# A change to a kernel

A Trainium2 kernel in Tile. Each change is traced through the code before it is run; then its result is given, and at the end why.

## The kernel

This version passes the check below.

~~~python
import math
from contextlib import ExitStack
import concourse.bass as bass
import concourse.tile as tile
from concourse import mybir
from concourse.masks import make_identity
from concourse._compat import with_exitstack
F32 = mybir.dt.float32
U32 = mybir.dt.uint32
BF16 = mybir.dt.bfloat16
AF = mybir.ActivationFunctionType
ALU = mybir.AluOpType
AX = mybir.AxisListType
PSUM = bass.MemoryType.PSUM
DRAM = bass.MemoryType.DRAM
P = 128
B, C, T = 32, 128, 1024
NT = T // P
NH0, CH = 8, 64
DH0 = C // NH0
NCH = T // CH
NEG = -1000000000.0
EPS = 1e-05
NH1, NKV, HD = 32, 8, 32
KV = NKV * HD
R = 16
LORA = 2.0
KN = 30
KR = 32
TINY = 1e-20
LOWEST = -3.4028234663852886e38
CT = 2 * NT
NCK = B * NT // CT
CW = CT * KN
HALF_PI = math.pi / 2.0
def bcast(ap, axis, n):
    v = ap.unsqueeze(axis)
    shape = list(v.shape)
    shape[axis] = n
    return v.to_broadcast(shape)
@with_exitstack
def stacked_xattn_kernel(ctx: ExitStack, tc: tile.TileContext, io: dict, out: bass.AP):
    nc = tc.nc
    V, S, PE = nc.vector, nc.scalar, nc.tensor
    const = ctx.enter_context(tc.tile_pool(name="const", bufs=1))
    dram1 = ctx.enter_context(tc.tile_pool(name="dram1", bufs=1, space=DRAM))
    ident = const.tile([P, P], F32, name="ident")
    make_identity(nc, ident)
    mean_ones = const.tile([P, P], F32, name="mean_ones")
    V.memset(mean_ones, 1.0 / P)
    eps_t = const.tile([P, 1], F32, name="eps_t")
    V.memset(eps_t, EPS)
    NG = P // 4
    hl_d = dram1.tile([P, B, 2, NT * NG], BF16, name="hl_d")
    hi_d = dram1.tile([B * NT, KR, P], BF16, name="hi_d")
    quad = const.tile([P, 1], F32, name="quad")
    for q in range(4):
        V.memset(quad[32 * q : 32 * q + 32, :], 8.0 * q)
    att_d = dram1.tile([P, B * NT * KR], F32, name="att_d")
    x3_d = dram1.tile([P, B * NT * C], F32, name="x3_d")
    with ExitStack() as st:
        l3 = st.enter_context(tc.tile_pool(name="l3", bufs=1))
        kw = st.enter_context(tc.tile_pool(name="kw", bufs=2))
        kv_ = st.enter_context(tc.tile_pool(name="kv", bufs=3))
        w1p = st.enter_context(tc.tile_pool(name="w1p", bufs=1))
        pd_ps = st.enter_context(tc.tile_pool(name="pd_ps", bufs=2, space=PSUM))
        sm_ps = st.enter_context(tc.tile_pool(name="sm_ps", bufs=1, space=PSUM))
        g_ps = st.enter_context(tc.tile_pool(name="g_ps", bufs=1, space=PSUM))
        neg_one = l3.tile([P, 1], F32, name="neg_one")
        V.memset(neg_one, -1.0)
        neg_half = l3.tile([P, P], F32, name="neg_half")
        V.memset(neg_half, -0.5)
        co = l3.tile([P, B * NT * KN, 3], F32, name="co")
        cent = l3.tile([P, B * NT, 3], F32, name="cent")
        nc.sync.dma_start(cent, io["pts"].rearrange("(t p) i -> p t i", p=P))
        def small(name, n):
            t = l3.tile([P, n], F32, name=name)
            nc.sync.dma_start(t, io[name].partition_broadcast(P))
            return t
        W1, g1, b1 = small("W1", 36), small("g1", 6), small("b1", 6)
        W2, g2, b2 = small("W2", 18), small("g2", 3), small("b2", 3)
        W3, g3, b3 = small("W3", 3), small("g3", 1), small("b3", 1)
        u1 = l3.tile([P, 6, 3], F32, name="u1")
        ub = l3.tile([P, 6], F32, name="ub")
        W1v = W1.rearrange("p (j i) -> p j i", i=6)
        V.tensor_reduce(ub, W1v[:, :, 3:6], AX.X, ALU.add)
        V.tensor_scalar(ub, ub, 1.0 / 3.0, None, ALU.mult)
        V.tensor_tensor(u1, W1v[:, :, 0:3], W1v[:, :, 3:6], ALU.add)
        V.tensor_tensor(u1, u1, bcast(ub, 2, 3), ALU.subtract)
        ctab = l3.tile([P, 3, B, 3, NT], BF16, name="ctab")
        rest = l3.tile([P, B, 3, NT], F32, name="rest")
        V.tensor_copy(rest, cent.rearrange("p (b l) i -> p b i l", l=NT))
        for i in range(3):
            V.tensor_copy(ctab[:, i], rest)
            if i < 2:
                V.tensor_tensor(rest, rest, ctab[:, i], ALU.subtract)
        iota_p = l3.tile([P, 1], F32, name="iota_p")
        nc.gpsimd.iota(iota_p, pattern=[[0, 1]], base=0, channel_multiplier=1,
                       allow_small_or_imprecise_dtypes=True)
        iota_l = l3.tile([P, NT], F32, name="iota_l")
        nc.gpsimd.iota(iota_l, pattern=[[1, NT]], base=0, channel_multiplier=0,
                       allow_small_or_imprecise_dtypes=True)
        st1 = l3.tile([P, 6, NCK, 6], F32, name="st1")
        st2 = l3.tile([P, 3, NCK, 6], F32, name="st2")
        st3 = l3.tile([P, 1, NCK, 6], F32, name="st3")
        def work(tag):
            return w1p.tile([P, CW], F32, name=tag, tag=tag, bufs=2 if tag in "hqtw" else 1)
        def knn(b):
            p = kw.tile([P, T], F32, name="p")
            nc.sync.dma_start(p, io["ctx"][b])
            sq = kw.tile([P, T], F32, name="sq")
            S.activation(sq, p, AF.Square)
            xx_ps = sm_ps.tile([P, NT], F32, name="xx_ps")
            for t in range(NT):
                PE.matmul(xx_ps[:, t : t + 1], sq[:, t * P : t * P + P], neg_one, start=True, stop=True)
            idx = kw.tile([P, NT, KR], U32, name="idx")
            nxx = kw.tile([P, NT], F32, name="nxx")
            S.copy(nxx, xx_ps)
            for t in range(NT):
                pd = pd_ps.tile([P, T], F32, name="pd")
                for h in range(2):
                    s = slice(512 * h, 512 * h + 512)
                    PE.matmul(pd[:, s], p[:, t * P : t * P + P], p[:, s], start=True, stop=False)
                    PE.matmul(pd[:, s], neg_half, sq[:, s], start=False, stop=True)
                v = kv_.tile([P, T], F32, name="v")
                S.activation(v, pd, AF.Identity, bias=nxx[:, t : t + 1], scale=2.0)
                top = kv_.tile([P, 8], F32, name="top")
                for r in range(KR // 8):
                    ix = idx[:, t, 8 * r : 8 * r + 8]
                    V.max(top, v)
                    V.max_index(ix, top, v)
                    if r < KR // 8 - 1:
                        V.match_replace(v, top, v, LOWEST)
            n = slice(b * NT, (b + 1) * NT)
            ixt = kw.tile([P, NT, NG], U32, name="ixt")
            V.transpose(ixt.rearrange("p t g -> p (t g)"), idx.rearrange("p t k -> p (t k)"))
            u = kw.tile([P, NT, NG], U32, name="u")
            V.tensor_scalar(u, ixt, P - 1, None, ALU.bitwise_and)
            hl = kw.tile([P, 2, NT, NG], BF16, name="hl")
            V.tensor_copy(hl[:, 0], u)
            for q in range(4):
                h = slice(q * NG, q * NG + NG)
                nc.sync.dma_start(hi_d[n, :, h].rearrange("t k g -> k t g"), hl[h, 0])
            V.tensor_scalar(u, ixt, 7, None, ALU.logical_shift_right)
            V.tensor_scalar(hl[:, 1], u, quad, None, ALU.add)
            nc.sync.dma_start(hl_d[:, b], hl.rearrange("p e t g -> p e (t g)"))
            V.tensor_scalar(idx, idx, 7, None, ALU.logical_shift_right)
            lof = kw.tile([P, NT * KR], BF16, name="lof")
            V.tensor_copy(lof, idx.rearrange("p t k -> p (t k)"))
            el = kw.tile([P, NT * KR, NT], BF16, name="el", bufs=1)
            V.tensor_tensor(el, bcast(iota_l, 1, NT * KR), bcast(lof, 2, NT), ALU.is_equal)
            for t in range(NT):
                oh = kv_.tile([P, KN, P], BF16, name="oh", bufs=2)
                nc.sync.dma_start(
                    oh.rearrange("p k n -> p (k n)"),
                    hi_d[b * NT + t, 0:KN, :].rearrange("k n -> (k n)").partition_broadcast(P),
                )
                V.tensor_scalar(oh, oh, iota_p, None, ALU.is_equal)
                gps = g_ps.tile([P, 2, 512], F32, name="gps")
                for k in range(KN):
                    c0 = k % (KN // 2) * 3 * NT
                    for i in range(3):
                        PE.matmul(
                            gps[:, k // (KN // 2), c0 : c0 + 3 * NT],
                            oh[:, k, :],
                            ctab[:, i, b].rearrange("p i l -> p (i l)"),
                            start=(i == 0),
                            stop=(i == 2),
                        )
                sel = kv_.tile([P, KN, 3, NT], F32, name="sel", bufs=2)
                for h in range(2):
                    ks = slice(h * (KN // 2), (h + 1) * (KN // 2))
                    V.tensor_tensor(
                        sel[:, ks],
                        gps[:, h, 0 : 12 * KN].rearrange("p (k i l) -> p k i l", i=3, l=NT),
                        bcast(el[:, t * KR + ks.start : t * KR + ks.stop, :], 2, 3),
                        ALU.mult,
                    )
                V.tensor_reduce(co[:, (b * NT + t) * KN : (b * NT + t + 1) * KN, :], sel, AX.X, ALU.add)
        def atan2(dst, y, x, signed_x):
            ay, q, t = work("ay"), work("q"), work("t")
            S.activation(ay, y, AF.Abs)
            if signed_x:
                ax = work("ax")
                S.activation(ax, x, AF.Abs)
            else:
                ax = x
            V.tensor_tensor(q, ax, ay, ALU.max)
            V.reciprocal(q, q)
            V.tensor_tensor(t, ax, ay, ALU.min)
            V.tensor_tensor(q, q, t, ALU.mult)
            S.activation(q, q, AF.Arctan)
            V.tensor_tensor(t, ay, ax, ALU.is_gt)
            V.tensor_scalar(t, t, -2.0, None, ALU.mult)
            V.scalar_tensor_tensor(q, t, 1.0, q, ALU.add, ALU.mult)
            V.scalar_tensor_tensor(q, t, -HALF_PI / 2.0, q, ALU.mult, ALU.add)
            if signed_x:
                V.tensor_scalar(t, x, 0.0, -2.0, ALU.is_lt, ALU.mult)
                V.scalar_tensor_tensor(q, t, 1.0, q, ALU.add, ALU.mult)
                V.scalar_tensor_tensor(q, t, -HALF_PI, q, ALU.mult, ALU.add)
            V.tensor_scalar(t, y, 0.0, -2.0, ALU.is_lt, ALU.mult)
            V.scalar_tensor_tensor(dst, t, 1.0, q, ALU.add, ALU.mult)
        def sph(c):
            cols = slice(c * CW, c * CW + CW)
            cc = co[:, cols, :]
            rel = []
            for i in range(3):
                d = work(f"r{i}")
                V.tensor_tensor(
                    d.rearrange("p (t k) -> p t k", k=KN),
                    cc[:, :, i].rearrange("p (t k) -> p t k", k=KN),
                    bcast(cent[:, c * CT : c * CT + CT, i], 2, KN),
                    ALU.subtract,
                )
                rel.append(d)
            xr, yr, zr = rel
            s2, r2, w = work("s2"), work("rr"), work("w")
            S.activation(s2, xr, AF.Square)
            S.activation(w, yr, AF.Square)
            V.tensor_tensor(s2, s2, w, ALU.add)
            S.activation(w, zr, AF.Square)
            V.tensor_tensor(r2, s2, w, ALU.add)
            sxy = work("sxy")
            V.tensor_scalar(sxy, s2, TINY, None, ALU.max)
            S.activation(sxy, sxy, AF.Sqrt)
            V.tensor_scalar(w, r2, TINY, None, ALU.max)
            S.activation(cc[:, :, 0], w, AF.Sqrt)
            for y, x, q2 in ((zr, sxy, r2), (yr, xr, s2)):
                V.scalar_tensor_tensor(y, q2, TINY, y, ALU.is_ge, ALU.mult)
                V.scalar_tensor_tensor(x, q2, TINY, x, ALU.is_ge, ALU.mult)
                V.scalar_tensor_tensor(x, q2, TINY, x, ALU.is_lt, ALU.add)
            atan2(cc[:, :, 1], zr, sxy, False)
            atan2(cc[:, :, 2], yr, xr, True)
            for j in range(6):
                h = work("h")
                S.activation(h, cc[:, :, 0], AF.Copy, scale=u1[:, j, 0:1])
                for i in (1, 2):
                    V.scalar_tensor_tensor(h, cc[:, :, i], u1[:, j, i : i + 1], h, ALU.mult, ALU.add)
                V.bn_stats(st1[:, j, c, :], h)
        def bn_coefs(name, stats, n, g, bb):
            mv = l3.tile([P, n, 2], F32, name=f"mv_{name}")
            for j in range(n):
                V.bn_aggr(mv[:, j, :], stats[:, j, :, :].rearrange("p c s -> p (c s)"))
            mps = sm_ps.tile([P, 2 * n], F32, name=f"mps_{name}", tag="mps")
            mu = l3.tile([P, n], F32, name=f"mu_{name}")
            d = l3.tile([P, n], F32, name=f"d_{name}")
            a = l3.tile([P, n], F32, name=f"a_{name}")
            cst = l3.tile([P, n], F32, name=f"c_{name}")
            V.tensor_copy(d, mv[:, :, 0])
            PE.matmul(mps[:, 0:n], mean_ones, d, start=True, stop=True)
            V.tensor_copy(mu, mps[:, 0:n])
            V.tensor_tensor(d, d, mu, ALU.subtract)
            V.tensor_tensor(d, d, d, ALU.mult)
            V.tensor_tensor(d, d, mv[:, :, 1], ALU.add)
            PE.matmul(mps[:, n : 2 * n], mean_ones, d, start=True, stop=True)
            S.activation(a, mps[:, n : 2 * n], AF.Sqrt, bias=eps_t)
            V.reciprocal(a, a)
            V.tensor_tensor(a, a, g, ALU.mult)
            V.tensor_tensor(cst, mu, a, ALU.mult)
            V.tensor_tensor(cst, bb, cst, ALU.subtract)
            return a, cst
        def lrelu(dst, z):
            V.scalar_tensor_tensor(dst, z, 0.2, z, ALU.mult, ALU.max)
        for c in range(NCK):
            for b in (2 * c, 2 * c + 1):
                knn(b)
            if c:
                sph(c - 1)
        sph(NCK - 1)
        a1, c1 = bn_coefs("1", st1, 6, g1, b1)
        ua = l3.tile([P, 6, 3], F32, name="ua")
        V.tensor_tensor(ua, u1, bcast(a1, 2, 3), ALU.mult)
        for c in range(NCK):
            cc = co[:, c * CW : c * CW + CW, :]
            acc = [work(f"r{i}") for i in range(3)]
            for j in range(6):
                z = work("h")
                S.activation(z, cc[:, :, 0], AF.Identity, scale=ua[:, j, 0:1], bias=c1[:, j : j + 1])
                for i in (1, 2):
                    V.scalar_tensor_tensor(z, cc[:, :, i], ua[:, j, i : i + 1], z, ALU.mult, ALU.add)
                y = work("q")
                lrelu(y, z)
                for i in range(3):
                    wij = W2[:, 6 * i + j : 6 * i + j + 1]
                    if j == 0:
                        S.activation(acc[i], y, AF.Copy, scale=wij)
                    else:
                        dst = cc[:, :, i] if j == 5 else acc[i]
                        V.scalar_tensor_tensor(dst, y, wij, acc[i], ALU.mult, ALU.add)
            for i in range(3):
                V.bn_stats(st2[:, i, c, :], cc[:, :, i])
        a2, c2 = bn_coefs("2", st2, 3, g2, b2)
        for c in range(NCK):
            cc = co[:, c * CW : c * CW + CW, :]
            acc = work("r0")
            for i in range(3):
                z = work("h")
                S.activation(z, cc[:, :, i], AF.Identity, scale=a2[:, i : i + 1], bias=c2[:, i : i + 1])
                y = work("q")
                lrelu(y, z)
                if i == 0:
                    S.activation(acc, y, AF.Copy, scale=W3[:, 0:1])
                else:
                    dst = cc[:, :, 0] if i == 2 else acc
                    V.scalar_tensor_tensor(dst, y, W3[:, i : i + 1], acc, ALU.mult, ALU.add)
            V.bn_stats(st3[:, 0, c, :], cc[:, :, 0])
        a3, c3 = bn_coefs("3", st3, 1, g3, b3)
        for c in range(NCK):
            cc = co[:, c * CW : c * CW + CW, :]
            z, y = work("h"), work("q")
            S.activation(z, cc[:, :, 0], AF.Identity, scale=a3, bias=c3)
            lrelu(y, z)
            yv = y.rearrange("p (t k) -> p t k", k=KN)
            mx = kw.tile([P, CT], F32, name="mx3")
            V.tensor_reduce(mx, yv, AX.X, ALU.max)
            V.tensor_tensor(yv, yv, bcast(mx, 2, KN), ALU.subtract)
            S.activation(y, y, AF.Exp)
            sm = kw.tile([P, CT], F32, name="sm3")
            V.tensor_reduce(sm, yv, AX.X, ALU.add)
            V.reciprocal(sm, sm)
            yp = kw.tile([P, CT, KR], F32, name="yp")
            V.memset(yp[:, :, KN:KR], 0.0)
            V.tensor_tensor(yp[:, :, 0:KN], yv, bcast(sm, 2, KN), ALU.mult)
            nc.sync.dma_start(att_d[:, c * CT * KR : (c + 1) * CT * KR], yp.rearrange("p t k -> p (t k)"))
    lay = ExitStack()
    wts = lay.enter_context(tc.tile_pool(name="wts", bufs=1))
    ins = lay.enter_context(tc.tile_pool(name="ins", bufs=2))
    act = lay.enter_context(tc.tile_pool(name="act", bufs=5))
    wk = lay.enter_context(tc.tile_pool(name="wk", bufs=2))
    tn = lay.enter_context(tc.tile_pool(name="tn", bufs=4))
    mm_ps = lay.enter_context(tc.tile_pool(name="mm_ps", bufs=2, space=PSUM))
    sc_ps = lay.enter_context(tc.tile_pool(name="sc_ps", bufs=2, space=PSUM))
    tr_ps = lay.enter_context(tc.tile_pool(name="tr_ps", bufs=2, space=PSUM))
    o_ps = lay.enter_context(tc.tile_pool(name="o_ps", bufs=2, space=PSUM))
    hmask = wts.tile([P, NH0], F32, name="hmask")
    V.tensor_reduce(hmask, ident.rearrange("p (h d) -> p h d", d=DH0), AX.X, ALU.add)
    vmask = wts.tile([P, C], F32, name="vmask")
    vm = wts.tile([P, 2], F32, name="vm")
    V.tensor_reduce(vm, ident.rearrange("p (h k) -> p h k", k=CH), AX.X, ALU.add)
    V.tensor_copy(
        vmask.rearrange("p (g h d) -> p g h d", h=2, d=DH0),
        bcast(bcast(vm, 1, NH0 // 2), 3, DH0),
    )
    lw = {}
    for L in (0, 2):
        wi = wts.tile([P, 3 * C], F32, name=f"wi{L}")
        nc.sync.dma_start(wi, io[f"WiT{L}"])
        wo = wts.tile([P, C], F32, name=f"wo{L}")
        nc.sync.dma_start(wo, io[f"WoT{L}"])
        bi = wts.tile([P, 3], F32, name=f"bi{L}")
        nc.sync.dma_start(bi, io[f"bi{L}"])
        bo = wts.tile([P, 1], F32, name=f"bo{L}")
        nc.sync.dma_start(bo, io[f"bo{L}"])
        lw[L] = (wi, wo, bi, bo)
    NKB = T // P
    wq = wts.tile([P, NKB, T], F32, name="wq")
    nc.sync.dma_start(wq, io["Wq"].rearrange("(k p) n -> p k n", p=P))
    wkk = wts.tile([P, NKB, KV], F32, name="wkk")
    nc.sync.dma_start(wkk, io["Wk"].rearrange("(k p) n -> p k n", p=P))
    wv = wts.tile([P, NKB, KV], F32, name="wv")
    nc.sync.dma_start(wv, io["Wv"].rearrange("(k p) n -> p k n", p=P))
    wo1 = wts.tile([P, NKB, T], F32, name="wo1")
    nc.sync.dma_start(wo1, io["Wo"].rearrange("(k p) n -> p k n", p=P))
    for nm, w, n in (("q", wq, T), ("k", wkk, KV), ("v", wv, KV), ("o", wo1, T)):
        at = act.tile([R, T], F32, name=f"at_{nm}", tag="a4")
        nc.sync.dma_start(at, io[f"A{nm}T"])
        bt = act.tile([R, n], F32, name=f"bt_{nm}", tag="a4")
        nc.sync.dma_start(bt, io[f"B{nm}"])
        step = min(n, 512)
        for kb in range(NKB):
            lhs = at[:, kb * P : kb * P + P]
            for n0 in range(0, n, step):
                ps = mm_ps.tile([P, step], F32, name="lora_ps", tag="mm")
                PE.matmul(ps, lhs, bt[:, n0 : n0 + step], start=True, stop=True)
                V.scalar_tensor_tensor(
                    w[:, kb, n0 : n0 + step], ps, LORA, w[:, kb, n0 : n0 + step], ALU.mult, ALU.add
                )
    def softmax_rows(s, nh, scale):
        n = s.shape[2]
        S.activation(s, s, AF.Exp, scale=scale)
        sm = tn.tile([P, nh], F32, name="sm", tag=f"sm{nh}")
        V.tensor_reduce(sm, s, AX.X, ALU.add)
        V.reciprocal(sm, sm)
        V.tensor_tensor(s, s, bcast(sm, 2, n), ALU.mult)
    def transposed(s4):
        ps = tr_ps.tile([P, 4, P], F32, name="tr", tag="tr")
        for j in range(4):
            PE.transpose(ps[:, j, :], s4[:, j * P : j * P + P], ident)
        return ps
    def chunk_attention(L, cx, mrow, mbias, xin):
        wi, wo, bi, bo = lw[L]
        q = act.tile([P, T], F32, name="q", tag="a4")
        k = act.tile([P, T], F32, name="k", tag="a4")
        for n, dst in ((0, q), (1, k)):
            for h in range(2):
                ps = mm_ps.tile([P, 512], F32, name="qk_ps", tag="mm")
                PE.matmul(ps, wi[:, n * C : n * C + C], cx[:, 512 * h : 512 * h + 512], start=True, stop=True)
                S.activation(dst[:, 512 * h : 512 * h + 512], ps, AF.Identity, bias=bi[:, n : n + 1])
        vb = wk.tile([P, NCH, C], F32, name="vb", bufs=1)
        for g in range(NCH // 4):
            ps = mm_ps.tile([P, 4, C], F32, name="v_ps", tag="mm")
            for j in range(4):
                c0 = (4 * g + j) * CH
                for d in range(2):
                    PE.matmul(
                        ps[d * CH : d * CH + CH, j, :], cx[:, c0 : c0 + CH], wi[:, 2 * C : 3 * C], start=True, stop=True
                    )
            V.tensor_tensor(vb[:, 4 * g : 4 * g + 4, :], ps, bcast(vmask, 1, 4), ALU.mult)
        ot = act.tile([P, T], F32, name="ot", tag="a4")
        for h in range(2):
            ops = o_ps.tile([P, 512], F32, name="o0_ps", tag="o")
            for pr in range(NCH // 4):
                cp = h * (NCH // 2) + 2 * pr
                kb = wk.tile([P, 2, NH0, CH], F32, name="kb")
                V.tensor_tensor(
                    kb,
                    bcast(k[:, cp * CH : cp * CH + 2 * CH].rearrange("p (c n) -> p c n", n=CH), 2, NH0),
                    bcast(bcast(hmask, 1, 2), 3, CH),
                    ALU.mult,
                )
                sps = sc_ps.tile([P, NH0, CH], F32, name="s0_ps", tag="sc")
                for d in range(2):
                    PE.matmul(
                        sps[d * CH : d * CH + CH, :, :],
                        q[:, (cp + d) * CH : (cp + d) * CH + CH],
                        kb[:, d, :, :],
                        start=True,
                        stop=True,
                    )
                s = wk.tile([P, NH0, CH], F32, name="s0", tag="s", bufs=3)
                V.scalar_tensor_tensor(
                    s, sps, 1.0 / math.sqrt(DH0), bcast(mbias[:, cp // 2, :], 1, NH0), ALU.mult, ALU.add
                )
                mx = tn.tile([P, NH0], F32, name="mx0")
                V.tensor_reduce(mx, s, AX.X, ALU.max)
                V.tensor_tensor(s, s, bcast(mx, 2, CH), ALU.subtract)
                softmax_rows(s, NH0, 1.0)
                tps = transposed(s.rearrange("p h k -> p (h k)"))
                pt = wk.tile([P, 4, P], F32, name="pt0", tag="pt")
                S.copy(pt, tps)
                for d in range(2):
                    o0 = (2 * pr + d) * CH
                    for hp in range(4):
                        PE.matmul(
                            ops[hp * 32 : hp * 32 + 32, o0 : o0 + CH],
                            vb[:, cp + d, hp * 32 : hp * 32 + 32],
                            pt[:, hp, d * CH : d * CH + CH],
                            start=True,
                            stop=True,
                        )
            S.activation(ot[:, 512 * h : 512 * h + 512], ops, AF.Identity, bias=bi[:, 2:3])
        y = act.tile([P, T], F32, name="y", tag="a4")
        stt = tn.tile([P, 2, 6], F32, name="ln_st")
        for h in range(2):
            s = slice(512 * h, 512 * h + 512)
            ps = mm_ps.tile([P, 512], F32, name="out_ps", tag="mm")
            PE.matmul(ps, wo, ot[:, s], start=True, stop=True)
            V.scalar_tensor_tensor(y[:, s], ps, bo, mrow[:, s], ALU.add, ALU.mult)
            V.tensor_tensor(y[:, s], y[:, s], xin[:, s], ALU.add)
            V.bn_stats(stt[:, h, :], y[:, s])
        mv = tn.tile([P, 2], F32, name="ln_mv")
        V.bn_aggr(mv, stt.rearrange("p h s -> p (h s)"))
        rs = tn.tile([P, 1], F32, name="ln_rs")
        S.activation(rs, mv[:, 1:2], AF.Sqrt, bias=eps_t)
        V.reciprocal(rs, rs)
        V.tensor_scalar(y, y, mv[:, 0:1], rs, ALU.subtract, ALU.mult)
        return y
    def grouped_attention(x1, cxt):
        xt = act.tile([P, NKB, P], F32, name="xt", tag="a4")
        for h in range(2):
            S.copy(xt[:, 4 * h : 4 * h + 4, :], transposed(x1[:, 512 * h : 512 * h + 512]))
        qt = act.tile([P, 8, P], F32, name="qt", tag="a4")
        for G in range(2):
            ps = mm_ps.tile([P, 4, P], F32, name="q1_ps", tag="mm")
            for i in range(4):
                for kb in range(NKB):
                    PE.matmul(
                        ps[:, i, :],
                        wq[:, kb, (4 * G + i) * P : (4 * G + i) * P + P],
                        xt[:, kb, :],
                        start=(kb == 0),
                        stop=(kb == NKB - 1),
                    )
            S.copy(qt[:, 4 * G : 4 * G + 4, :], ps)
        kt = wk.tile([P, 2, P], F32, name="kt", bufs=1)
        ps = mm_ps.tile([P, 2, P], F32, name="k1_ps", tag="mm")
        for G in range(2):
            for kb in range(NKB):
                PE.matmul(
                    ps[:, G, :], wkk[:, kb, G * P : G * P + P], cxt[:, kb, :], start=(kb == 0), stop=(kb == NKB - 1)
                )
        S.copy(kt, ps)
        vt = wk.tile([P, KV], F32, name="vt", bufs=1)
        ps = mm_ps.tile([P, KV], F32, name="v1_ps", tag="mm")
        for kb in range(NKB):
            PE.matmul(ps, cxt[:, kb, :], wv[:, kb, :], start=(kb == 0), stop=(kb == NKB - 1))
        S.copy(vt, ps)
        ct = act.tile([P, 8, P], F32, name="ct", tag="a4")
        for G in range(2):
            ops = o_ps.tile([P, 4, P], F32, name="o1_ps", tag="o")
            for m in range(4):
                rows = slice(m * HD, m * HD + HD)
                sps = sc_ps.tile([P, 4, P], F32, name="s1_ps", tag="sc")
                for i in range(4):
                    PE.matmul(sps[:, i, :], qt[rows, 4 * G + i, :], kt[rows, G, :], start=True, stop=True)
                mx = tn.tile([P, 4], F32, name="mx1")
                V.tensor_reduce(mx, sps, AX.X, ALU.max)
                s = wk.tile([P, 4, P], F32, name="s1", tag="s", bufs=3)
                V.tensor_tensor(s, sps, bcast(mx, 2, P), ALU.subtract)
                softmax_rows(s, 4, 1.0 / math.sqrt(HD))
                tps = transposed(s.rearrange("p i t -> p (i t)"))
                pt = wk.tile([P, 4, P], F32, name="pt1", tag="pt")
                S.copy(pt, tps)
                g = 4 * G + m
                PE.matmul(ops[rows, :, :], vt[:, g * HD : g * HD + HD], pt, start=True, stop=True)
            S.copy(ct[:, 4 * G : 4 * G + 4, :], ops)
        x2 = act.tile([P, T], F32, name="x2", tag="a4")
        for h in range(2):
            s = slice(512 * h, 512 * h + 512)
            ps = mm_ps.tile([P, 512], F32, name="o2_ps", tag="mm")
            for kb in range(8):
                PE.matmul(ps, ct[:, kb, :], wo1[:, kb, s], start=(kb == 0), stop=(kb == 7))
            V.tensor_tensor(x2[:, s], ps, x1[:, s], ALU.add)
        return x2
    def layers(b):
        cx = ins.tile([P, T], F32, name="cx")
        nc.sync.dma_start(cx, io["ctx"][b])
        xin = ins.tile([P, T], F32, name="xin", bufs=1)
        nc.sync.dma_start(xin, io["x"][b])
        cxt = ins.tile([P, NKB, P], F32, name="cxt", bufs=1)
        nc.sync.dma_start(cxt, io["ctxT"][b].rearrange("(k p) s -> p k s", p=P))
        mrow = ins.tile([P, T], F32, name="mrow", bufs=1)
        nc.sync.dma_start(mrow, io["mask"][b].partition_broadcast(P))
        mb = ins.tile([P, NCH // 2, CH], F32, name="mb", bufs=1)
        for d in range(2):
            h = slice(d * CH, d * CH + CH)
            mv = mrow[h, :].rearrange("p (a d n) -> p a d n", d=2, n=CH)[:, :, d, :]
            V.tensor_scalar(mb[h, :, :], mv, 0.0, 1.0, ALU.is_gt, ALU.subtract)
        V.tensor_scalar(mb, mb, -NEG, None, ALU.mult)
        x1 = chunk_attention(0, cx, mrow, mb, xin)
        x2 = grouped_attention(x1, cxt)
        x3 = chunk_attention(2, cx, mrow, mb, x2)
        x3t = ins.tile([P, NT, C], F32, name="x3t")
        for h in range(2):
            S.copy(x3t[:, 4 * h : 4 * h + 4, :], transposed(x3[:, 512 * h : 512 * h + 512]))
        nc.sync.dma_start(x3_d[:, b * NT * C : (b + 1) * NT * C], x3t.rearrange("p t c -> p (t c)"))
    for b in range(B):
        layers(b)
    lay.close()
    ag = ctx.enter_context(tc.tile_pool(name="ag", bufs=1))
    ab = ctx.enter_context(tc.tile_pool(name="ab", bufs=2))
    at_ps = ctx.enter_context(tc.tile_pool(name="at_ps", bufs=2, space=PSUM))
    po_ps = ctx.enter_context(tc.tile_pool(name="po_ps", bufs=2, space=PSUM))
    iot_hi = ag.tile([P, P, NG], BF16, name="iot_hi")
    nc.gpsimd.iota(iot_hi, pattern=[[1, P], [0, NG]], base=0, channel_multiplier=0,
                   allow_small_or_imprecise_dtypes=True)
    iot_lo = ag.tile([P, 32, NG], BF16, name="iot_lo")
    nc.gpsimd.iota(iot_lo, pattern=[[1, 32], [0, NG]], base=0, channel_multiplier=0,
                   allow_small_or_imprecise_dtypes=True)
    def sums(b):
        x3t = ab.tile([P, NT, C], F32, name="x3t")
        nc.sync.dma_start(x3t, x3_d[:, b * NT * C : (b + 1) * NT * C])
        at = ab.tile([P, NT * KR], F32, name="att")
        nc.sync.dma_start(at, att_d[:, b * NT * KR : (b + 1) * NT * KR])
        hl = ab.tile([P, 2, NT, NG], BF16, name="hl")
        nc.sync.dma_start(hl.rearrange("p e t g -> p e (t g)"), hl_d[:, b])
        att = ab.tile([P, NT * KR], F32, name="attt")
        V.transpose(att, at)
        ap = ab.tile([P, 3, NT * KR], BF16, name="ap")
        for i in range(3):
            V.tensor_copy(ap[:, i, :], att)
            if i < 2:
                V.tensor_tensor(att, att, ap[:, i, :], ALU.subtract)
        for T4 in range(NT // 4):
            po = po_ps.tile([P, 4, C], F32, name="po")
            for t4 in range(4):
                t = 4 * T4 + t4
                oh = ab.tile([P, P, NG], BF16, name="oh")
                V.tensor_tensor(oh, iot_hi, bcast(hl[:, 0, t, :], 1, P), ALU.is_equal)
                wm = ab.tile([P, 32, NG], BF16, name="wm")
                V.tensor_tensor(wm, iot_lo, bcast(hl[:, 1, t, :], 1, 32), ALU.is_equal)
                wp = ab.tile([P, 3, 32, NG], BF16, name="wp")
                for i in range(3):
                    V.tensor_tensor(
                        wp[:, i, :, :], wm, bcast(ap[:, i, t * NG : (t + 1) * NG], 1, 32), ALU.mult
                    )
                ps = at_ps.tile([P, NG, 32], F32, name="at_ps")
                for g in range(NG):
                    for i in range(3):
                        PE.matmul(ps[:, g, :], oh[:, :, g], wp[:, i, :, g], start=(i == 0), stop=(i == 2))
                wt = ab.tile([P, NT, 4, NG], F32, name="wt")
                S.copy(wt, ps.rearrange("p g (q l) -> p l q g", l=NT))
                for l in range(NT):
                    PE.matmul(
                        po[:, t4, :],
                        wt[:, l, :, :].rearrange("p q g -> p (q g)"),
                        x3t[:, l, :],
                        start=(l == 0),
                        stop=(l == NT - 1),
                    )
            y = ab.tile([P, 4, C], F32, name="yo")
            V.tensor_tensor(y, po, x3t[:, 4 * T4 : 4 * T4 + 4, :], ALU.add)
            nc.sync.dma_start(out[b].rearrange("(t p) c -> p t c", p=P)[:, 4 * T4 : 4 * T4 + 4, :], y)
    for b in range(B):
        sums(b)
def kernel(**inputs):
    import numpy as np
    import concourse.bacc as bacc
    from concourse.bass_utils import run_bass_kernel_spmd
    a = {k: np.asarray(v) for k, v in inputs.items()}
    c = a["ctx_4096"]
    arrays = {
        "x": a["x"],
        "ctx": c,
        "ctxT": c.transpose(0, 2, 1),
        "pts": c[:, :3, :].transpose(0, 2, 1).reshape(B * T, 3),
        "mask": a["mask_Bx1x4096_ff1"].reshape(B, T),
    }
    for L in (0, 2):
        arrays[f"WiT{L}"] = a[f"L{L}_xattn_W_in"].T
        arrays[f"WoT{L}"] = a[f"L{L}_xattn_W_out"].T
        arrays[f"bi{L}"] = a[f"L{L}_xattn_b_in"].reshape(3, C).T
        arrays[f"bo{L}"] = a[f"L{L}_xattn_b_out"].reshape(C, 1)
    def by_blocks(w):
        return w.reshape(2, 4, 4, HD, -1).transpose(0, 2, 1, 3, 4).reshape(w.shape)
    for n in "qkvo":
        W, A, Bm = (a[f"L1_xattn_{m}{n}"] for m in "WAB")
        if n == "q":
            W, Bm = by_blocks(W.T).T, by_blocks(Bm.T).T
        if n == "o":
            W, A = by_blocks(W), by_blocks(A)
        arrays[f"W{n}"], arrays[f"A{n}T"], arrays[f"B{n}"] = W, A.T, Bm
    for n in ("W1", "g1", "b1", "W2", "g2", "b2", "W3", "g3", "b3"):
        arrays[n] = a[f"L3_xattn_{n}"].reshape(-1)
    nc = bacc.Bacc("TRN2", target_bir_lowering=False, num_devices=1)
    feed, io = {}, {}
    for name, v in arrays.items():
        v = np.ascontiguousarray(v)
        feed[f"in_{name}"] = v
        io[name] = nc.dram_tensor(f"in_{name}", v.shape, mybir.dt.from_np(v.dtype), kind="ExternalInput").ap()
    out = nc.dram_tensor("out", (B, T, C), F32, kind="ExternalOutput").ap()
    with tile.TileContext(nc) as tc:
        stacked_xattn_kernel(tc, io, out)
    r = run_bass_kernel_spmd(nc, [feed], core_ids=[0])
    return np.ascontiguousarray(np.asarray(r.results[0]["out"]).transpose(0, 2, 1))
~~~

## The check

Each version is built for the chip and then run in the instruction-level simulator with its race detector on. The run must end, and the outputs must be finite and agree with the reference within bounds. A version can fail by a data race, a semaphore race, a deadlock, NaN or inf, wrong values, a read of memory that it has not written, or a refusal by the build. The simulator fills memory that was never written with NaN and refuses most reads of bytes that still belong to an earlier tile. Tile gives a tile its slot at its first write; tiles of one tag take their slots in the order in which the code first writes them, while other ready work may be reordered; a deadlock over slots is found when the kernel is built.

## Change 1, to the kernel above

~~~diff
--- before.py
+++ after.py
@@ -325,22 +325,28 @@
     lay = ExitStack()
     wts = lay.enter_context(tc.tile_pool(name="wts", bufs=1))
     ins = lay.enter_context(tc.tile_pool(name="ins", bufs=2))
-    act = lay.enter_context(tc.tile_pool(name="act", bufs=5))
+    act = lay.enter_context(tc.tile_pool(name="act", bufs=6))
     wk = lay.enter_context(tc.tile_pool(name="wk", bufs=2))
     tn = lay.enter_context(tc.tile_pool(name="tn", bufs=4))
     mm_ps = lay.enter_context(tc.tile_pool(name="mm_ps", bufs=2, space=PSUM))
     sc_ps = lay.enter_context(tc.tile_pool(name="sc_ps", bufs=2, space=PSUM))
     tr_ps = lay.enter_context(tc.tile_pool(name="tr_ps", bufs=2, space=PSUM))
     o_ps = lay.enter_context(tc.tile_pool(name="o_ps", bufs=2, space=PSUM))
-    hmask = wts.tile([P, NH0], F32, name="hmask")
-    V.tensor_reduce(hmask, ident.rearrange("p (h d) -> p h d", d=DH0), AX.X, ALU.add)
-    vmask = wts.tile([P, C], F32, name="vmask")
-    vm = wts.tile([P, 2], F32, name="vm")
-    V.tensor_reduce(vm, ident.rearrange("p (h k) -> p h k", k=CH), AX.X, ALU.add)
-    V.tensor_copy(
-        vmask.rearrange("p (g h d) -> p g h d", h=2, d=DH0),
-        bcast(bcast(vm, 1, NH0 // 2), 3, DH0),
-    )
+    pm = wts.tile([P, 2], F32, name="pm")
+    V.tensor_reduce(pm, ident.rearrange("p (g h d) -> p h g d", h=2, d=DH0), AX.XY, ALU.add)
+    half = wts.tile([6, P], BF16, name="half")
+    parts, left = [], NEG * math.sqrt(DH0)
+    for i in range(3):
+        m, e = math.frexp(left)
+        parts.append(math.ldexp(float(int(m * 256)), e - 8))
+        left -= parts[i]
+    assert left == 0.0
+    for d in range(2):
+        hb = wts.tile([P, 3, P], BF16, name=f"hb{d}")
+        V.memset(hb, 0.0)
+        for i in range(3):
+            V.memset(hb[:, i, d * CH : d * CH + CH], parts[i])
+            nc.sync.dma_start(half[3 * d + i : 3 * d + i + 1, :], hb[0:1, i, :])
     lw = {}
     for L in (0, 2):
         wi = wts.tile([P, 3 * C], F32, name=f"wi{L}")
@@ -351,7 +357,9 @@
         nc.sync.dma_start(bi, io[f"bi{L}"])
         bo = wts.tile([P, 1], F32, name=f"bo{L}")
         nc.sync.dma_start(bo, io[f"bo{L}"])
-        lw[L] = (wi, wo, bi, bo)
+        bk = wts.tile([P, 2], F32, name=f"bk{L}")
+        V.tensor_scalar(bk, pm, bi[:, 1:2], None, ALU.mult)
+        lw[L] = (wi, wo, bi, bo, bk)
     NKB = T // P
     wq = wts.tile([P, NKB, T], F32, name="wq")
     nc.sync.dma_start(wq, io["Wq"].rearrange("(k p) n -> p k n", p=P))
@@ -375,80 +383,102 @@
                 V.scalar_tensor_tensor(
                     w[:, kb, n0 : n0 + step], ps, LORA, w[:, kb, n0 : n0 + step], ALU.mult, ALU.add
                 )
-    def softmax_rows(s, nh, scale):
-        n = s.shape[2]
-        S.activation(s, s, AF.Exp, scale=scale)
-        sm = tn.tile([P, nh], F32, name="sm", tag=f"sm{nh}")
-        V.tensor_reduce(sm, s, AX.X, ALU.add)
-        V.reciprocal(sm, sm)
-        V.tensor_tensor(s, s, bcast(sm, 2, n), ALU.mult)
+    vbs, vts = [], []
+    for i in range(2):
+        vb = wts.tile([P, NCH, NH0 // 2, 2 * DH0 + 2], F32, name=f"vb{i}")
+        V.memset(vb, 0.0)
+        for h in range(2):
+            V.memset(vb[h * CH : h * CH + CH, :, :, 2 * DH0 + h : 2 * DH0 + h + 1], 1.0)
+        vbs.append(vb)
+        vt = wts.tile([P, NKV, HD + 1], F32, name=f"vt{i}")
+        V.memset(vt, 1.0)
+        vts.append(vt)
     def transposed(s4):
         ps = tr_ps.tile([P, 4, P], F32, name="tr", tag="tr")
         for j in range(4):
             PE.transpose(ps[:, j, :], s4[:, j * P : j * P + P], ident)
         return ps
-    def chunk_attention(L, cx, mrow, mbias, xin):
-        wi, wo, bi, bo = lw[L]
+    def weights_of(sps, nh, scale):
+        n = sps.shape[2]
+        mx = tn.tile([P, nh], F32, name="mx", tag=f"mx{nh}")
+        V.tensor_reduce(mx, sps, AX.X, ALU.max)
+        s = wk.tile([P, nh, n], F32, name="s", tag="s", bufs=3)
+        V.tensor_tensor(s, sps, bcast(mx, 2, n), ALU.subtract)
+        S.activation(s, s, AF.Exp, scale=scale)
+        pt = wk.tile([P, 4, P], F32, name="pt", tag="pt", bufs=3)
+        S.copy(pt, transposed(s.rearrange("p h k -> p (h k)")))
+        return pt
+    def chunk_attention(L, cx, mrow, mkey, xin, vb):
+        wi, wo, bi, bo, bk = lw[L]
         q = act.tile([P, T], F32, name="q", tag="a4")
-        k = act.tile([P, T], F32, name="k", tag="a4")
-        for n, dst in ((0, q), (1, k)):
-            for h in range(2):
-                ps = mm_ps.tile([P, 512], F32, name="qk_ps", tag="mm")
-                PE.matmul(ps, wi[:, n * C : n * C + C], cx[:, 512 * h : 512 * h + 512], start=True, stop=True)
-                S.activation(dst[:, 512 * h : 512 * h + 512], ps, AF.Identity, bias=bi[:, n : n + 1])
-        vb = wk.tile([P, NCH, C], F32, name="vb", bufs=1)
-        for g in range(NCH // 4):
-            ps = mm_ps.tile([P, 4, C], F32, name="v_ps", tag="mm")
-            for j in range(4):
-                c0 = (4 * g + j) * CH
-                for d in range(2):
+        k = wk.tile([P, 2, T], F32, name="k")
+        for h in range(2):
+            s = slice(512 * h, 512 * h + 512)
+            ps = mm_ps.tile([P, 512], F32, name="q_ps", tag="mm")
+            PE.matmul(ps, wi[:, 0:C], cx[:, s], start=True, stop=True)
+            S.activation(q[:, s], ps, AF.Identity, bias=bi[:, 0:1])
+            ps = mm_ps.tile([P, 512], F32, name="k_ps", tag="mm")
+            PE.matmul(ps, wi[:, C : 2 * C], cx[:, s], start=True, stop=True)
+            for e in range(2):
+                S.activation(k[:, e, s], ps, AF.Identity, bias=bk[:, e : e + 1], scale=pm[:, e : e + 1])
+        wvh = wi[:, 2 * C : 3 * C].rearrange("p (g h d) -> p h g d", h=2, d=DH0)
+        for g in range(2):
+            ps = mm_ps.tile([P, NCH // 2, NH0 // 2, DH0], F32, name="v_ps", tag="mm")
+            for j in range(NCH // 2):
+                c0 = (g * (NCH // 2) + j) * CH
+                for e in range(2):
                     PE.matmul(
-                        ps[d * CH : d * CH + CH, j, :], cx[:, c0 : c0 + CH], wi[:, 2 * C : 3 * C], start=True, stop=True
+                        ps[e * CH : e * CH + CH, j, :, :], cx[:, c0 : c0 + CH], wvh[:, e], start=True, stop=True
                     )
-            V.tensor_tensor(vb[:, 4 * g : 4 * g + 4, :], ps, bcast(vmask, 1, 4), ALU.mult)
+            for e in range(2):
+                h = slice(e * CH, e * CH + CH)
+                S.copy(vb[h, g * (NCH // 2) : (g + 1) * (NCH // 2), :, e * DH0 : (e + 1) * DH0], ps[h])
         ot = act.tile([P, T], F32, name="ot", tag="a4")
         for h in range(2):
-            ops = o_ps.tile([P, 512], F32, name="o0_ps", tag="o")
+            on = wk.tile([P, 4, C], F32, name="on")
             for pr in range(NCH // 4):
-                cp = h * (NCH // 2) + 2 * pr
-                kb = wk.tile([P, 2, NH0, CH], F32, name="kb")
-                V.tensor_tensor(
-                    kb,
-                    bcast(k[:, cp * CH : cp * CH + 2 * CH].rearrange("p (c n) -> p c n", n=CH), 2, NH0),
-                    bcast(bcast(hmask, 1, 2), 3, CH),
-                    ALU.mult,
-                )
+                a = h * (NCH // 4) + pr
                 sps = sc_ps.tile([P, NH0, CH], F32, name="s0_ps", tag="sc")
                 for d in range(2):
-                    PE.matmul(
-                        sps[d * CH : d * CH + CH, :, :],
-                        q[:, (cp + d) * CH : (cp + d) * CH + CH],
-                        kb[:, d, :, :],
-                        start=True,
-                        stop=True,
-                    )
-                s = wk.tile([P, NH0, CH], F32, name="s0", tag="s", bufs=3)
-                V.scalar_tensor_tensor(
-                    s, sps, 1.0 / math.sqrt(DH0), bcast(mbias[:, cp // 2, :], 1, NH0), ALU.mult, ALU.add
-                )
-                mx = tn.tile([P, NH0], F32, name="mx0")
-                V.tensor_reduce(mx, s, AX.X, ALU.max)
-                V.tensor_tensor(s, s, bcast(mx, 2, CH), ALU.subtract)
-                softmax_rows(s, NH0, 1.0)
-                tps = transposed(s.rearrange("p h k -> p (h k)"))
-                pt = wk.tile([P, 4, P], F32, name="pt0", tag="pt")
-                S.copy(pt, tps)
+                    t0 = (2 * a + d) * CH
+                    for g in range(NH0 // 2):
+                        r = slice(32 * g, 32 * g + 32)
+                        PE.matmul(
+                            sps[d * CH : d * CH + CH, 2 * g : 2 * g + 2, :],
+                            q[r, t0 : t0 + CH],
+                            k[r, :, t0 : t0 + CH],
+                            start=True,
+                            stop=False,
+                        )
+                PE.matmul(sps, half, bcast(mkey[:, a, :], 1, NH0), start=False, stop=True)
+                pt = weights_of(sps, NH0, 1.0 / math.sqrt(DH0))
+                if pr % 2 == 0:
+                    ops = o_ps.tile([P, 2, NH0 // 2, 2 * DH0 + 2], F32, name="o0_ps", tag="o")
                 for d in range(2):
-                    o0 = (2 * pr + d) * CH
-                    for hp in range(4):
+                    for hp in range(NH0 // 2):
                         PE.matmul(
-                            ops[hp * 32 : hp * 32 + 32, o0 : o0 + CH],
-                            vb[:, cp + d, hp * 32 : hp * 32 + 32],
+                            ops[d * CH : d * CH + CH, pr % 2, hp, :],
                             pt[:, hp, d * CH : d * CH + CH],
+                            vb[:, 2 * a + d, hp, :],
                             start=True,
                             stop=True,
                         )
-            S.activation(ot[:, 512 * h : 512 * h + 512], ops, AF.Identity, bias=bi[:, 2:3])
+                if pr % 2 == 1:
+                    o = ops.rearrange("p a h n -> p (a h) n")
+                    rc = tn.tile([P, NH0, 2], F32, name="rc0")
+                    V.reciprocal(rc, o[:, :, 2 * DH0 :])
+                    V.tensor_tensor(
+                        on[:, pr - 1 : pr + 1, :].rearrange("p a (h e d) -> p (a h) e d", e=2, d=DH0),
+                        o[:, :, 0 : 2 * DH0].rearrange("p h (e d) -> p h e d", d=DH0),
+                        bcast(rc, 3, DH0),
+                        ALU.mult,
+                    )
+            S.activation(
+                ot[:, 512 * h : 512 * h + 512],
+                transposed(on.rearrange("p a c -> p (a c)")),
+                AF.Identity,
+                bias=bi[:, 2:3],
+            )
         y = act.tile([P, T], F32, name="y", tag="a4")
         stt = tn.tile([P, 2, 6], F32, name="ln_st")
         for h in range(2):
@@ -456,16 +486,15 @@
             ps = mm_ps.tile([P, 512], F32, name="out_ps", tag="mm")
             PE.matmul(ps, wo, ot[:, s], start=True, stop=True)
             V.scalar_tensor_tensor(y[:, s], ps, bo, mrow[:, s], ALU.add, ALU.mult)
-            V.tensor_tensor(y[:, s], y[:, s], xin[:, s], ALU.add)
+            nc.gpsimd.tensor_tensor(y[:, s], y[:, s], xin[:, s], ALU.add)
             V.bn_stats(stt[:, h, :], y[:, s])
         mv = tn.tile([P, 2], F32, name="ln_mv")
         V.bn_aggr(mv, stt.rearrange("p h s -> p (h s)"))
         rs = tn.tile([P, 1], F32, name="ln_rs")
-        S.activation(rs, mv[:, 1:2], AF.Sqrt, bias=eps_t)
-        V.reciprocal(rs, rs)
+        nc.gpsimd.tensor_scalar(rs, mv[:, 1:2], EPS, -0.5, ALU.add, ALU.pow)
         V.tensor_scalar(y, y, mv[:, 0:1], rs, ALU.subtract, ALU.mult)
         return y
-    def grouped_attention(x1, cxt):
+    def grouped_attention(x1, cxt, vt):
         xt = act.tile([P, NKB, P], F32, name="xt", tag="a4")
         for h in range(2):
             S.copy(xt[:, 4 * h : 4 * h + 4, :], transposed(x1[:, 512 * h : 512 * h + 512]))
@@ -482,7 +511,7 @@
                         stop=(kb == NKB - 1),
                     )
             S.copy(qt[:, 4 * G : 4 * G + 4, :], ps)
-        kt = wk.tile([P, 2, P], F32, name="kt", bufs=1)
+        kt = wk.tile([P, 2, P], F32, name="kt")
         ps = mm_ps.tile([P, 2, P], F32, name="k1_ps", tag="mm")
         for G in range(2):
             for kb in range(NKB):
@@ -490,30 +519,33 @@
                     ps[:, G, :], wkk[:, kb, G * P : G * P + P], cxt[:, kb, :], start=(kb == 0), stop=(kb == NKB - 1)
                 )
         S.copy(kt, ps)
-        vt = wk.tile([P, KV], F32, name="vt", bufs=1)
-        ps = mm_ps.tile([P, KV], F32, name="v1_ps", tag="mm")
+        ps = mm_ps.tile([P, NKV, HD], F32, name="v1_ps", tag="mm")
         for kb in range(NKB):
             PE.matmul(ps, cxt[:, kb, :], wv[:, kb, :], start=(kb == 0), stop=(kb == NKB - 1))
-        S.copy(vt, ps)
+        S.copy(vt[:, :, 0:HD], ps)
+        on = act.tile([P, 2, 4, 4, HD], F32, name="on1", tag="a4")
         ct = act.tile([P, 8, P], F32, name="ct", tag="a4")
         for G in range(2):
-            ops = o_ps.tile([P, 4, P], F32, name="o1_ps", tag="o")
             for m in range(4):
                 rows = slice(m * HD, m * HD + HD)
                 sps = sc_ps.tile([P, 4, P], F32, name="s1_ps", tag="sc")
                 for i in range(4):
                     PE.matmul(sps[:, i, :], qt[rows, 4 * G + i, :], kt[rows, G, :], start=True, stop=True)
-                mx = tn.tile([P, 4], F32, name="mx1")
-                V.tensor_reduce(mx, sps, AX.X, ALU.max)
-                s = wk.tile([P, 4, P], F32, name="s1", tag="s", bufs=3)
-                V.tensor_tensor(s, sps, bcast(mx, 2, P), ALU.subtract)
-                softmax_rows(s, 4, 1.0 / math.sqrt(HD))
-                tps = transposed(s.rearrange("p i t -> p (i t)"))
-                pt = wk.tile([P, 4, P], F32, name="pt1", tag="pt")
-                S.copy(pt, tps)
-                g = 4 * G + m
-                PE.matmul(ops[rows, :, :], vt[:, g * HD : g * HD + HD], pt, start=True, stop=True)
-            S.copy(ct[:, 4 * G : 4 * G + 4, :], ops)
+                pt = weights_of(sps, 4, 1.0 / math.sqrt(HD))
+                if m % 2 == 0:
+                    ops = o_ps.tile([P, 2, 4, HD + 1], F32, name="o1_ps", tag="o")
+                for i in range(4):
+                    PE.matmul(ops[:, m % 2, i, :], pt[:, i, :], vt[:, 4 * G + m, :], start=True, stop=True)
+                if m % 2 == 1:
+                    rc = tn.tile([P, 2, 4], F32, name="rc1")
+                    V.reciprocal(rc, ops[:, :, :, HD])
+                    V.tensor_tensor(
+                        on[:, G, :, m - 1 : m + 1, :].rearrange("p i m d -> p m i d"),
+                        ops[:, :, :, 0:HD],
+                        bcast(rc, 3, HD),
+                        ALU.mult,
+                    )
+            S.copy(ct[:, 4 * G : 4 * G + 4, :], transposed(on[:, G].rearrange("p i m d -> p (i m d)")))
         x2 = act.tile([P, T], F32, name="x2", tag="a4")
         for h in range(2):
             s = slice(512 * h, 512 * h + 512)
@@ -525,22 +557,24 @@
     def layers(b):
         cx = ins.tile([P, T], F32, name="cx")
         nc.sync.dma_start(cx, io["ctx"][b])
-        xin = ins.tile([P, T], F32, name="xin", bufs=1)
+        xin = ins.tile([P, T], F32, name="xin")
         nc.sync.dma_start(xin, io["x"][b])
-        cxt = ins.tile([P, NKB, P], F32, name="cxt", bufs=1)
+        cxt = ins.tile([P, NKB, P], F32, name="cxt")
         nc.sync.dma_start(cxt, io["ctxT"][b].rearrange("(k p) s -> p k s", p=P))
-        mrow = ins.tile([P, T], F32, name="mrow", bufs=1)
+        mrow = ins.tile([P, T], F32, name="mrow")
         nc.sync.dma_start(mrow, io["mask"][b].partition_broadcast(P))
-        mb = ins.tile([P, NCH // 2, CH], F32, name="mb", bufs=1)
+        mk = ins.tile([6, NCH // 2, CH], F32, name="mk")
         for d in range(2):
-            h = slice(d * CH, d * CH + CH)
-            mv = mrow[h, :].rearrange("p (a d n) -> p a d n", d=2, n=CH)[:, :, d, :]
-            V.tensor_scalar(mb[h, :, :], mv, 0.0, 1.0, ALU.is_gt, ALU.subtract)
-        V.tensor_scalar(mb, mb, -NEG, None, ALU.mult)
-        x1 = chunk_attention(0, cx, mrow, mb, xin)
-        x2 = grouped_attention(x1, cxt)
-        x3 = chunk_attention(2, cx, mrow, mb, x2)
-        x3t = ins.tile([P, NT, C], F32, name="x3t")
+            nc.sync.dma_start(
+                mk[3 * d : 3 * d + 3],
+                io["mask"][b].rearrange("(a d n) -> d a n", d=2, n=CH)[d].partition_broadcast(3),
+            )
+        mkey = ins.tile([6, NCH // 2, CH], BF16, name="mkey")
+        V.tensor_scalar(mkey, mk, 0.0, None, ALU.is_le)
+        x1 = chunk_attention(0, cx, mrow, mkey, xin, vbs[0])
+        x2 = grouped_attention(x1, cxt, vts[b % 2])
+        x3 = chunk_attention(2, cx, mrow, mkey, x2, vbs[1])
+        x3t = ins.tile([P, NT, C], F32, name="x3t", bufs=1)
         for h in range(2):
             S.copy(x3t[:, 4 * h : 4 * h + 4, :], transposed(x3[:, 512 * h : 512 * h + 512]))
         nc.sync.dma_start(x3_d[:, b * NT * C : (b + 1) * NT * C], x3t.rearrange("p t c -> p (t c)"))
~~~

### Trace

1. The hunks in order.
- `act` goes from 5 to 6 slots of tag `a4`, 4096 B each.
- `hmask`, `vmask` and `vm` go. `pm` [P,2], `half` [6,P] BF16, `hb0`/`hb1` [P,3,P] BF16 and the constants `parts` come.
- `bk{L}` [P,2] is added to `lw`.
- `softmax_rows` goes; persistent `vb0/1` and `vt0/1` and the helper `weights_of` come; `pt` has 3 slots.
- `chunk_attention`: `k` becomes [P,2,T] in `wk`, V is copied to `vb`, and scores in one bank of tag `sc` are built from 8 small matmuls plus one mask matmul. `ops` becomes [P,2,4,34], and `on` is transposed into `ot`.
- LayerNorm: the residual add and the `pow` go to GpSimd.
- `grouped_attention`: `kt` has 2 slots, `vt` gets a ones column, `ops` becomes [P,2,4,33], and `on1` takes tag `a4`.
- `layers`: inputs are double-buffered, `mk`/`mkey` replace `mb`, and `x3t` has one slot.

2. Does SBUF still fit? Bytes per partition:
- const: 512+512+4+4 = 1032.
- wts: pm 8, half 256, hb 1536, wi 3072, wo 1024, bi 24, bo 8, bk 16, wq 32768, wkk 8192, wv 8192, wo1 32768, vb 2·16·4·34·4 = 17408, vt 2·8·33·4 = 2112; sum 107384.
- ins: cx, xin, cxt and mrow 8192 each, mk 4096, mkey 2048, x3t 4096; sum 43008.
- act: 24576.
- wk: k 16384, s 6144, pt 6144, on 4096, kt 2048; sum 34816.
- tn: (32+16+64+48+8+4+32)·4 = 816.

The total is 211632. The Trainium skill's SBUF page gives about 208 KiB usable, or 212992. Rounding small tiles up to 32 B adds about 560, giving 212192. It fits narrowly. PSUM tags mm, sc, tr and o take 2 banks each, 8 in all, and `ops` holds 272 or 264 fp32, within 512.

3. Do the constants close the assert? `left` is -4e9. The first part is -238·2^24 = -3992977408, leaving -7022592. The second is -214·2^15 = -7012352, leaving -10240. The third is -160·2^6, leaving 0. The assert passes, and each part has 8 significant bits, exact in BF16.

4. Are all six rows of `half` written? For d=0, i=0..2, rows 0..2 come from `hb0`; d=1 gives rows 3..5. `V.memset(hb, 0.0)` precedes, so the other 64 columns are zero. `mk[0:3]` and `mk[3:6]` are both filled by DMA, then `mkey` is written by a Vector op from partition 0. Query half d receives only the mask of chunk 2a+d. This closes.

5. Is the parity selection right? `pm[:, e]` sums identity columns of heads with parity e, so it is 1 on those channels. `k[:, e] = pm*ps + pm*bi` zeroes the other parity. Rows 32g..32g+31 hold heads 2g and 2g+1, so `k[r, :, ...]` over 32 contracted rows gives two heads in 128 columns. The operands are [32,64] and [32,2,64], the output [64,2,64]. The values intended are right.

6. What does the bank hold after the eight small matmuls? `sps` is [P,8,64] fp32, exactly 2048 B, one bank. For d=0, all writes touch quadrants 0 and 1:
- g=0, `start=True, stop=False`: bits cleared, columns 0..127 written and set.
- g=1, `start=True`: the Trainium skill's PSUM page says the first-matmul flag clears the bits of the whole 2 KiB bank on every quadrant written. Columns 0..127 lose their bits; 128..255 are set.
- g=2: only 256..383 stay set.
- g=3: only 384..511 stay set.

The data of columns 0..383 remains, but its bits are clear. For d=1 the same happens on quadrants 2 and 3, without touching 0 and 1.

7. Does the mask matmul then add? `PE.matmul(sps, half, bcast(mkey[:, a, :], 1, NH0), start=False, stop=True)` covers 128 partitions and 512 columns. Where the bit is set (heads 6 and 7) it adds. Where it is clear (heads 0..5) it overwrites. Their scores become 0 for a kept key and -4e9 for a masked one; the q·k products are lost. The first trip (h=0, pr=0, a=0), a middle one (a=3) and the last (a=7) are identical, because every new `sps` repeats the sequence. No instruction between g=0 and the mask matmul consumes the partial scores.

8. What follows in `weights_of`? The row max of heads 0..5 is 0 or -4e9, subtraction gives 0 or -4e9, and exp gives 1 or 0. The weights are finite and uniform over kept keys. The ones columns give positive sums, at least 1 from the max element, so the reciprocal is finite. Six of eight heads average V in both layer 0 and layer 2. By the page's rule this is a numeric fault without NaN.

9. Do the small matmuls have another hazard? Their operands start at partitions 0, 32, 64 and 96, so they are four row tiles writing the same bank and quadrants. Tile's page gives two TensorE instructions queue order only and asks for one PSUM tile per row tile, and the skill's PSUM page reports a collision for different row tiles there. On silicon this is a second fault at 128 columns. Whether the simulator's detector models it between two instructions of one engine is not printed. The bit fault of step 7 needs no overlap.

10. The output path. `pt[:, hp, d*CH:...]` is [128,64], and `vb[:, 2a+d, hp, :]` has 34 columns, of which 32 and 33 are sums for the two heads. `memset(vb, 0.0)` and the ones writes cover what `S.copy` leaves. These groups complete singly with start and stop, so cleared bits harm nothing. Both `pr % 2` halves are written before `V.reciprocal`. `(a h)` merges with stride 4·32 = 128. `transposed(on)` gives channels on partitions. Closed.

11. Grouped attention: `rows` differ per m, and each m has its own `sps`. `on1` is laid out G,i,m,d, so its transpose puts m·32+d on partitions in block i, as `by_blocks` expects. `vt` column 32 keeps its 1.0, because the copy writes only `0:HD`.

12. GpSimd work: `y`, `xin`, `mv` and `rs` are all SBUF, so its PSUM ban is not met. (var+eps)^-0.5 matches the removed Sqrt and reciprocal. Whether the build takes `pow` on that engine the Trainium skill does not say.

13. Slot cycle: the `a4` order is q, ot, y, xt, qt, on1, ct, x2, q, ot, y. `x1` (third) is last read for `x2` (eighth), while the next q (ninth) can take any free slot of the tag once `x2` has been given its own. `x2` is read by y three tiles later. No tile waits for a reader that waits on it.

14. The row-tile collision of step 9 would be met earlier if it were detected, but that is less certain. Space and slots close. The forecast is a mismatch with the reference.

Verdict before the run: it gives wrong values (chance of passing: 10 in 100).

### Result

The version was refused by the build.

~~~text
AssertionError: tensor_scalar on nc.gpsimd: op0=add and op1=pow must each be one of bypass, add, subtract, mult, max, min, is_equal, is_gt, is_ge, is_le, is_lt, the Pool engine's TENSOR_SCALAR op set (neuron-cc: NCC_IXCG966 "Instruction engine check failed (Pool)"; a bit-vector op pair is a Vector-engine-only form there, NCC_IBIR766). not_equal and the bit-vector ops run on nc.vector.tensor_scalar; divide, pow, mod and abs_max on neither engine's tensor_scalar
  line 677, in kernel: stacked_xattn_kernel(tc, io, out)
  line 582, in stacked_xattn_kernel: layers(b)
  line 574, in layers: x1 = chunk_attention(0, cx, mrow, mkey, xin, vbs[0])
  line 494, in chunk_attention: nc.gpsimd.tensor_scalar(rs, mv[:, 1:2], EPS, -0.5, ALU.add, ALU.pow)
~~~

## Trying a fix

The message refuses `nc.gpsimd.tensor_scalar(rs, mv[:, 1:2], EPS, -0.5, ALU.add, ALU.pow)` at line 494, which change 1 put in for `Sqrt` and `reciprocal`: `pow` is outside the Pool engine's listed ops and, the message adds, on neither engine's `tensor_scalar`. Step 12 left this open. It is the only printed `pow`; a repair must compute (var+EPS)^-0.5 otherwise, and the two removed lines do so with `eps_t`.

Behind the refusal stands step 7's fault: each of four `start=True` matmuls per `d` clears the bank's bits on its quadrants, so the `start=False` mask matmul overwrites columns 0 to 383. Issuing the mask matmul first, alone with `start=True`, sets every bit of the 128 partitions and 512 columns; by these bits the eight products would then add.

~~~diff
--- before.py
+++ after.py
@@ -440,4 +440,5 @@
                 a = h * (NCH // 4) + pr
                 sps = sc_ps.tile([P, NH0, CH], F32, name="s0_ps", tag="sc")
+                PE.matmul(sps, half, bcast(mkey[:, a, :], 1, NH0), start=True, stop=False)
                 for d in range(2):
                     t0 = (2 * a + d) * CH
@@ -448,8 +449,7 @@
                             q[r, t0 : t0 + CH],
                             k[r, :, t0 : t0 + CH],
-                            start=True,
-                            stop=False,
+                            start=False,
+                            stop=True,
                         )
-                PE.matmul(sps, half, bcast(mkey[:, a, :], 1, NH0), start=False, stop=True)
                 pt = weights_of(sps, NH0, 1.0 / math.sqrt(DH0))
                 if pr % 2 == 0:
@@ -492,5 +492,6 @@
         V.bn_aggr(mv, stt.rearrange("p h s -> p (h s)"))
         rs = tn.tile([P, 1], F32, name="ln_rs")
-        nc.gpsimd.tensor_scalar(rs, mv[:, 1:2], EPS, -0.5, ALU.add, ALU.pow)
+        S.activation(rs, mv[:, 1:2], AF.Sqrt, bias=eps_t)
+        V.reciprocal(rs, rs)
         V.tensor_scalar(y, y, mv[:, 0:1], rs, ALU.subtract, ALU.mult)
         return y
~~~

No `pow` remains, and each score column receives the mask once and its product once, so all eight heads keep their scores. No tile is added, so the total near 212192 of about 212,800 bytes stays, narrowly inside. The main risk is step 9: four row tiles still write one bank and its quadrants, which the detector may report. The build has also not yet reached grouped attention. A pass is somewhat likelier than not. Chance of passing: 55 in 100.

The patched version failed with a data race.

~~~text
PsumBankConflict: PSUM bank conflict (core 0): PE WRITE(s0_ps_34485) and the earlier PE WRITE(s0_ps_34485) both use PSUM bank 2, partitions 0-31, and nothing orders them: the earlier instruction is PE instruction #47439 and engine PE is only synchronized with PE instructions through #47419. PSUM collision: two Tensor Engine matmuls from different row tiles (stationary operands at SBUF partitions 0 and 32, tiling mode 32x64) write the same PSUM bank quadrant (partitions 0-63 and 0-63) without ordering. The PE array runs different row tiles of one tiling mode concurrently; on trn2 this is NRT error 1004 (PSUM_COLLISION) at 4 or more fp32 columns per matmul and silently wrong sums at 1-2 columns. Order the two with a semaphore wait, or put them on different banks. (neuron-cc's scheduler fences such pairs, in a pass concourse does not run; Tile serializes the accesses to each PSUM bank.)
[cut]
~~~

### A second try, on top of the first

The run shows the `pow` refusal gone and the build complete; the collision of step 9, which the refusal hid and the first patch left, now shows. The message, cut at its end, names `s0_ps`, stationary operands at partitions 0 and 32, and output partitions 0-63. With `d`=0 these are `q[r, t0 : t0 + CH]` for `g`=0 and `g`=1, whose slice `r`, set by change 1, makes different row tiles in bank 2. PE is synchronized only through #47419, before #47439, and queue order does not separate row tiles. Four banks per score tile do not fit beside the other tags, so each product must contract all 128 rows: `k` times a head mask gives `kb`, of the same total size. The mask operands get zero rows, and every write uses one row tile.

~~~diff
--- before.py
+++ after.py
@@ -333,7 +333,8 @@
     tr_ps = lay.enter_context(tc.tile_pool(name="tr_ps", bufs=2, space=PSUM))
     o_ps = lay.enter_context(tc.tile_pool(name="o_ps", bufs=2, space=PSUM))
-    pm = wts.tile([P, 2], F32, name="pm")
-    V.tensor_reduce(pm, ident.rearrange("p (g h d) -> p h g d", h=2, d=DH0), AX.XY, ALU.add)
-    half = wts.tile([6, P], BF16, name="half")
+    hmask = wts.tile([P, NH0], F32, name="hmask")
+    V.tensor_reduce(hmask, ident.rearrange("p (h d) -> p h d", d=DH0), AX.X, ALU.add)
+    half = wts.tile([P, P], BF16, name="half")
+    V.memset(half, 0.0)
     parts, left = [], NEG * math.sqrt(DH0)
     for i in range(3):
@@ -358,7 +359,5 @@
         bo = wts.tile([P, 1], F32, name=f"bo{L}")
         nc.sync.dma_start(bo, io[f"bo{L}"])
-        bk = wts.tile([P, 2], F32, name=f"bk{L}")
-        V.tensor_scalar(bk, pm, bi[:, 1:2], None, ALU.mult)
-        lw[L] = (wi, wo, bi, bo, bk)
+        lw[L] = (wi, wo, bi, bo)
     NKB = T // P
     wq = wts.tile([P, NKB, T], F32, name="wq")
@@ -410,7 +409,7 @@
         return pt
     def chunk_attention(L, cx, mrow, mkey, xin, vb):
-        wi, wo, bi, bo, bk = lw[L]
+        wi, wo, bi, bo = lw[L]
         q = act.tile([P, T], F32, name="q", tag="a4")
-        k = wk.tile([P, 2, T], F32, name="k")
+        k = wk.tile([P, T], F32, name="k")
         for h in range(2):
             s = slice(512 * h, 512 * h + 512)
@@ -420,6 +419,5 @@
             ps = mm_ps.tile([P, 512], F32, name="k_ps", tag="mm")
             PE.matmul(ps, wi[:, C : 2 * C], cx[:, s], start=True, stop=True)
-            for e in range(2):
-                S.activation(k[:, e, s], ps, AF.Identity, bias=bk[:, e : e + 1], scale=pm[:, e : e + 1])
+            S.activation(k[:, s], ps, AF.Identity, bias=bi[:, 1:2])
         wvh = wi[:, 2 * C : 3 * C].rearrange("p (g h d) -> p h g d", h=2, d=DH0)
         for g in range(2):
@@ -441,15 +439,20 @@
                 sps = sc_ps.tile([P, NH0, CH], F32, name="s0_ps", tag="sc")
                 PE.matmul(sps, half, bcast(mkey[:, a, :], 1, NH0), start=True, stop=False)
+                kb = wk.tile([P, 2, NH0, CH], F32, name="kb")
+                V.tensor_tensor(
+                    kb,
+                    bcast(k[:, 2 * a * CH : 2 * a * CH + 2 * CH].rearrange("p (c n) -> p c n", n=CH), 2, NH0),
+                    bcast(bcast(hmask, 1, 2), 3, CH),
+                    ALU.mult,
+                )
                 for d in range(2):
                     t0 = (2 * a + d) * CH
-                    for g in range(NH0 // 2):
-                        r = slice(32 * g, 32 * g + 32)
-                        PE.matmul(
-                            sps[d * CH : d * CH + CH, 2 * g : 2 * g + 2, :],
-                            q[r, t0 : t0 + CH],
-                            k[r, :, t0 : t0 + CH],
-                            start=False,
-                            stop=True,
-                        )
+                    PE.matmul(
+                        sps[d * CH : d * CH + CH, :, :],
+                        q[:, t0 : t0 + CH],
+                        kb[:, d, :, :],
+                        start=False,
+                        stop=True,
+                    )
                 pt = weights_of(sps, NH0, 1.0 / math.sqrt(DH0))
                 if pr % 2 == 0:
@@ -571,6 +574,7 @@
                 io["mask"][b].rearrange("(a d n) -> d a n", d=2, n=CH)[d].partition_broadcast(3),
             )
-        mkey = ins.tile([6, NCH // 2, CH], BF16, name="mkey")
-        V.tensor_scalar(mkey, mk, 0.0, None, ALU.is_le)
+        mkey = ins.tile([P, NCH // 2, CH], BF16, name="mkey")
+        V.memset(mkey, 0.0)
+        V.tensor_scalar(mkey[0:6], mk, 0.0, None, ALU.is_le)
         x1 = chunk_attention(0, cx, mrow, mkey, xin, vbs[0])
         x2 = grouped_attention(x1, cxt, vts[b % 2])
~~~

All three writers of `s0_ps` now contract 128 rows; the two products use disjoint column tiles and add to the bits that the mask matmul set. `k` and `kb` take 8192 bytes each, together the 16384 that `k` held, so the narrow fit stays, and the run has shown that it builds. The open risk is a check on the 128-column mask matmul beside 64-column products, or a value fault in later code. A pass is likely. Chance of passing: 80 in 100.

The patched version passed the check.

The last run confirms that the patched version builds, meets no race and agrees with the reference, though it was not run on a chip. The patch cures the fault; it gives up `pow` and the `pm`/`bk` parity split, with a Vector multiply per pair back. "must contract all 128 rows" is too strong: a wait would do, or separate banks, with a single four-bank score slot and `o` sharing `mm`. No run tested the zero rows alone.

## Why change 1 failed

The message itself states the deciding rule: on `nc.gpsimd`, both operations of `tensor_scalar` have to be in a fixed list. Shapes, memories and data play no part. Before the change a ScalarE `Sqrt` and `V.reciprocal` did this work.

The runs showed a second fault. Queue order does not separate TensorE writes from different row tiles of one tiling mode, so two of them to one bank and quadrant conflict unless a wait or an explicit drain orders them; different banks or quadrants, or one common row tile, serve too. The removed score matmuls contracted all 128 rows.

On a chip. The build refuses this version, so no program exists and nothing reaches a chip.

The trace in hindsight. Step 12 reached the line but left it open whether the build takes `pow` on that engine, and step 14 dropped it from the ranking. It checked the memories and the formula, but not the operation against the instruction form. The printed change showed a new pair, `ALU.add, ALU.pow`, replacing an accepted `AF.Sqrt` activation and `V.reciprocal`; the direct `nc.gpsimd` calls in the kernel before the change were only `iota`, so nothing vouched for it. The rule itself had to be known.

Step 9 named the row-tile collision and left its detection open; the first try's run reported it. Steps 6 to 8 concern the cleared bits. By the skill's PSUM page they stand, but no run tested them alone, since the first try already put the mask matmul first. The patched version keeps that order and uses one row tile for the whole bank. Step 14 was wrong to rank a run-time mismatch first, since a refusal precedes any run. The byte sums of step 2 recount correctly.

To carry over. When a change moves arithmetic to a `tensor_scalar`, check each of its two operations against the set that this instruction form accepts on that engine. An operation outside the set is refused by the build, ahead of any numeric fault; by the message, `pow` is accepted on neither engine's `tensor_scalar`.
